# A change to a kernel

A Trainium2 kernel in raw Bass. Each change is traced through the code before it is run; then its result is given, and at the end why.

## The inputs

From the reference program:

~~~python
kernel_name = 'mk_decoder_preln_d4_seqx_r8_66ca7a'
~~~

The reference program's inputs, by name, type and shape:

~~~text
x: float32 [1, 1024, 128]
ctx_1024: float32 [1, 6404, 128]
mask_SxS_bc0: bool [1024, 1024]
mask_BxSxS2_if1: int32 [1, 1024, 6404]
mask_BxS2_bk0: bool [1, 6404]
mask_BxS2_if0: int32 [1, 6404]
L0_attn_Wq: float32 [128, 128]
L0_attn_Wk: float32 [32, 128]
L0_attn_Wv: float32 [32, 128]
L0_attn_Wp: float32 [128, 128]
L0_attn_q_gain: float32 [16]
L0_xattn_Wq: float32 [128, 128]
L0_xattn_Wk: float32 [128, 128]
L0_xattn_Wv: float32 [128, 128]
L0_xattn_hist_W: float32 [128, 256]
L0_xattn_hist_b: float32 [256]
L0_xattn_hist_ln_g: float32 [256]
L0_xattn_hist_ln_b: float32 [256]
L0_xattn_ctx_W1: float32 [256, 64]
L0_xattn_ctx_b1: float32 [64]
L0_xattn_ctx_W2: float32 [64, 1]
L0_xattn_ctx_b2: float32 [1]
L0_xattn_kg_W1: float32 [256, 128]
L0_xattn_kg_b1: float32 [128]
L0_xattn_kg_ln_g: float32 [128]
L0_xattn_kg_ln_b: float32 [128]
L0_xattn_kg_W2: float32 [128, 144]
L0_xattn_kg_b2: float32 [144]
L0_xattn_proj_W: float32 [128, 128]
L0_xattn_proj_b: float32 [128]
L0_ffn_Wg: float32 [128, 8]
L0_ffn_W1: float32 [8, 128, 256]
L0_ffn_W2: float32 [8, 256, 128]
L1_attn_time_decay: float32 [128]
L1_attn_time_first: float32 [128]
L1_attn_time_mix_k: float32 [1, 1, 128]
L1_attn_time_mix_v: float32 [1, 1, 128]
L1_attn_time_mix_r: float32 [1, 1, 128]
L1_attn_W_key: float32 [128, 128]
L1_attn_W_value: float32 [128, 128]
L1_attn_W_receptance: float32 [128, 128]
L1_attn_W_output: float32 [128, 128]
L1_xattn_Wq: float32 [128, 128]
L1_xattn_Wk: float32 [128, 128]
L1_xattn_Wv: float32 [128, 128]
L1_xattn_Wo: float32 [128, 128]
L1_xattn_bo: float32 [128]
L1_ffn_W1: float32 [128, 512]
L1_ffn_b1: float32 [512]
L1_ffn_W2: float32 [512, 128]
L1_ffn_b2: float32 [128]
L2_attn_w_qkv: float32 [384, 128]
L2_attn_w_out: float32 [128, 128]
L2_attn_b_out: float32 [128]
L2_attn_proj: float32 [8, 16, 128]
L2_xattn_q_w: float32 [128, 128]
L2_xattn_q_b: float32 [128]
L2_xattn_kv_w: float32 [128, 256]
L2_xattn_kv_b: float32 [256]
L2_xattn_proj_w: float32 [128, 128]
L2_xattn_proj_b: float32 [128]
L2_ffn_gate_w: bfloat16 [32, 128]
L2_ffn_bias: float32 [32]
L2_ffn_W1: bfloat16 [32, 128, 64]
L2_ffn_W3: bfloat16 [32, 128, 64]
L2_ffn_W2: bfloat16 [32, 64, 128]
L2_ffn_sw1: bfloat16 [64, 128]
L2_ffn_sw3: bfloat16 [64, 128]
L2_ffn_sw2: bfloat16 [128, 64]
L3_attn_Wq: float32 [4, 128, 128]
L3_attn_Wk: float32 [4, 128, 128]
L3_attn_Wv: float32 [4, 128, 128]
L3_attn_Wg: float32 [4, 128, 128]
L3_attn_Wo: float32 [4, 128, 128]
L3_attn_W1: float32 [4, 128, 256]
L3_attn_W2: float32 [4, 256, 128]
L3_attn_ln_scale: float32 [128]
L3_attn_ln_bias: float32 [128]
L3_attn_gn_scale: float32 [4, 128]
L3_attn_gn_bias: float32 [4, 128]
L3_xattn_Wk: float32 [128, 128]
L3_xattn_bk: float32 [128]
L3_xattn_Wv: float32 [128, 128]
L3_xattn_bv: float32 [128]
L3_xattn_Wq: float32 [128, 128]
L3_xattn_bq: float32 [128]
L3_xattn_Woff: float32 [80, 128]
L3_xattn_boff: float32 [80]
L3_xattn_Wo: float32 [128, 128]
L3_xattn_bo: float32 [128]
L3_ffn_W1: float32 [8, 128, 512]
L3_ffn_b1: float32 [8, 512]
L3_ffn_W2: float32 [8, 512, 128]
L3_ffn_b2: float32 [8, 128]
~~~

## The kernel

This version passes the check below. Parts that the changes do not touch are left out, as marked.

~~~python
from contextlib import ExitStack
import concourse.bass as bass
from concourse import mybir
P = 128
T = 1024
NT = T // P
D = 128
H = 16
HD = D // H
S = 6404
KT = (S + P - 1) // P
SP = KT * P
BANK = 512
NBANK = 8
# ... lines 15 to 30 left out
    def step(self, ins):
        ins.then_inc(self.sem, 1)
        self.n += 1
        self.eng.wait_ge(self.sem, self.base + self.n)
# ... lines 35 to 44 left out
    def sb(self, name, shape, dt=F32):
# ... lines 46 to 64 left out
def mid(ap, n):
    return ap.unsqueeze(1).to_broadcast([ap.shape[0], n, ap.shape[1]])
# ... lines 67 to 70 left out
    def sb(self, name, shape, dt=F32):
# ... lines 72 to 80 left out
    k.wT = {n: k.sb("wT_" + n, [P, r]) for n, r in sw}
# ... lines 82 to 92 left out
        wide = {"L2_ffn_gate_w": 0, "L2_ffn_sw1": 1, "L2_ffn_sw3": 2}
# ... lines 94 to 143 left out
        stats = s.sb("stats", [P, NT, 6])
        both = s.sb("both", [P, NT, 2])
        var = s.sb("var", [P, NT])
        dev = s.sb("dev", [P, NT])
        inv = s.sb("inv", [P, NT])
# ... lines 149 to 209 left out
def row(k, name, n, at=0):
    return k.dram[name][at:at + n].partition_broadcast(P)
def project(k, srcT, tiles, w, n, dst, bias=None, act=None):
# ... lines 213 to 216 left out
        product = s.sem("product")
# ... lines 218 to 258 left out
        product = s.sem("product")
# ... lines 260 to 278 left out
def experts(k, E, F, w1, w2, func, gate=None, b1=None, b2=None, beside=None):
    nc = k.nc
    FC = F // P
    with Stage(nc) as s:
        hid = s.sb("hid", [P, 2, FC, T])
        up = s.sem("up")
# ... lines 285 to 352 left out
def relu_ffn(k):
    dr = k.dram
    F = 512
    FC = F // P
    with Stage(k.nc) as s:
        w1 = s.sb("w1", [P, F])
# ... lines 359 to 367 left out
def floor(o, nc, out, a, tmp):
    o.step(nc.vector.tensor_scalar(out[:], a[:], ROUND, -ROUND, ALU.add, ALU.add))
    o.step(nc.vector.tensor_tensor(tmp[:], out[:], a[:], ALU.is_gt))
    o.step(nc.vector.tensor_tensor(out[:], out[:], tmp[:], ALU.subtract))
# ... lines 372 to 376 left out
        self.raw = s.sb("mask_raw", [P, 3, S], I32)
# ... lines 378 to 392 left out
        wide = S // 4
# ... lines 394 to 403 left out
    def step(self, dve, ins):
        ins.then_inc(self.order, 1)
        self.steps += 1
        dve.wait_ge(self.order, self.steps)
# ... lines 408 to 415 left out
def choice_ffn(k, kept_in):
    nc, dr = k.nc, k.dram
    E, F = 8, 256
    FC = F // P
# ... lines 420 to 424 left out
        w1 = s.sb("w1", [P, E, F])
# ... lines 426 to 528 left out
        fall = s.sb("fall", [P, T])
# ... lines 530 to 541 left out
        product = s.sem("product")
# ... lines 543 to 624 left out
            product = g.sem("product")
# ... lines 626 to 654 left out
            qk = g.sem("qk")
# ... lines 656 to 658 left out
            scores = g.sem("scores")
# ... lines 660 to 679 left out
                def weigh(h):
                    pe.wait_ge(prod_ready, h + 1)
                    if h >= 1:
                        pe.wait_ge(done, h)
                    for t in range(NT):
                        last = nc.tensor.matmul(k.ps[:, 6, t * 32:t * 32 + HW + 1], prod[:, t, :], v1[:, t, h, :],
                                                start=True, stop=True)
                    last.then_inc(sums, 1)
# ... lines 688 to 751 left out
def routed_ffn(k):
    nc, dr = k.nc, k.dram
    E, F, TOP = 32, 64, 4
# ... lines 755 to 763 left out
            raw = g.sb("raw", [P, 3, E * F], BF16)
            before = g.sb("before", [P, P])
# ... lines 766 to 771 left out
            scores = g.sb("scores", [P, NT, E])
# ... lines 773 to 780 left out
            wide = g.sem("wide")
# ... lines 782 to 845 left out
            hid = g.sb("hid", [P, 2, T])
# ... lines 847 to 851 left out
            product = g.sem("product")
# ... lines 853 to 926 left out
SLOT = 64
# ... lines 928 to 1191 left out
HALVES = 2 * PAIRS
# ... lines 1193 to 1239 left out
    half = pieces()
# ... lines 1241 to 1273 left out
        nothing = s.sb("nothing", [P, BANK], mybir.dt.uint8)
# ... lines 1275 to 1465 left out
            def weigh(e):
                _, h, i = e
                ts = range(2 * i, min(2 * i + 2, KT))
                if i == 0:
                    pe.wait_ge(values_loaded[h % 2], 64 * (h // 2 + 1))
                    if h:
                        pe.wait_ge(sums_taken, h)
                pe.wait_ge(probs_ready, h * KT + ts[-1] + 1)
                for t in ts:
                    for first in range(2):
                        at = 32 * (2 * first + t % 2)
                        last = nc.tensor.matmul(k.ps[at:at + PAIR, 4, :], vstack[:, h % 2, first, t, :],
                                                probs[:, (h * KT + t) % slots, first, :],
                                                start=(t < 2), stop=(t >= KT - 2), skip_group_check=True)
                last.then_inc(weighed, 1)
# ... lines 1481 to 1620 left out
            scaled = g.sem("scaled")
# ... lines 1622 to 1715 left out
        mine = chunks_of(h + 2) if h + 2 < HALVES else []
# ... lines 1717 to 1870 left out
            def weigh(e):
                _, h, i = e
                p, b = divmod(h, 2)
                n = tiles_of(b)
                if i == 0 and h:
                    pe.wait_ge(sums_taken, h)
                pe.wait_ge(probs_ready, 2 * unit_at[h, 2 * i + 1] + 2)
                for t in (2 * i, 2 * i + 1):
                    q0 = first_column(b, t)
                    for a in range(2):
                        at = 32 * (2 * a + t % 2)
                        last = nc.tensor.matmul(k.ps[at:at + HD + 1, 3, q0:], vstack[:, p // 2, t, :],
                                                probs[:, unit_at[h, t] % slots, a, q0:],
                                                start=(t < 2), stop=(t >= n - 2), skip_group_check=True)
                last.then_inc(weighed, 1)
# ... lines 1886 to 1948 left out
                elif e[0] == "weigh" and e[2] == tiles_of(e[1] % 2) // 2 - 1:
# ... lines 1950 to 2017 left out
        inv = s.sb("inv", [P, NT])
# ... lines 2019 to 2043 left out
def ternary_attention(k):
    nc, dr = k.nc, k.dram
    KVH = 4
    KVD = KVH * HD
    N = D + 2 * KVD
    names = [("Wq", D), ("Wk", KVD), ("Wv", KVD), ("Wp", D)]
    with Stage(nc) as s:
        wT = s.sb("wT", [P, N + D], BF16)
# ... lines 2052 to 2064 left out
            inv = g.sb("inv", [P, 4])
# ... lines 2066 to 2111 left out
            var = g.sb("var", [P, NT, H + KVH])
            turn1 = g.sb("turn1", [P, NT, D + KVD])
            t1 = g.sb("t1", [P, NT, H, HD // 2])
            t2 = g.sb("t2", [P, NT, H, HD // 2])
            order = g.sem("order")
            product = g.sem("product")
# ... lines 2118 to 2171 left out
            product = g.sem("product")
# ... lines 2173 to 2187 left out
def context_kernels(k, kern, beside):
    nc, dr = k.nc, k.dram
    C, F = 2 * D, 64
# ... lines 2191 to 2194 left out
        w1 = s.sb("w1", [P, 2, F])
# ... lines 2196 to 2218 left out
            var = g.sb("var", [P, KT])
            order = g.sem("order")
            weights_ready = g.sem("weights_ready")
            product = g.sem("product")
# ... lines 2223 to 2272 left out
            hid = g.sb("hid", [F, 2, BANK])
            scaled = g.sem("scaled")
# ... lines 2275 to 2279 left out
            up = g.sem("up")
# ... lines 2281 to 2453 left out
ROWS_IN, ROWS_OUT = 32, 30
WINDOW = 4 * ROWS_OUT
# ... lines 2456 to 2484 left out
            product = g.sem("product")
# ... lines 2486 to 2585 left out
        scores = s.sem("scores")
# ... lines 2587 to 2668 left out
            def weigh(u, ts):
                pe.wait_ge(turned_kept, 2 * kept_before[u + 1] - (1 if 0 in ts else 0))
                if 0 in ts:
                    pe.wait_ge(cleared, 5)
                    if u:
                        pe.wait_ge(done, u)
                for t in ts:
                    for j in range(4):
                        last = nc.tensor.matmul(k.ps[32 * j:32 * j + HD + 1, 7, 0:P], v[:, t, 4 * (u % 4) + j, :],
                                                powerT[:, u % 2, t, j].rearrange("p i r -> p (i r)"),
                                                start=(t == 0), stop=(t == NT - 1), skip_group_check=True)
                if NT - 1 in ts:
                    last.then_inc(weighed, 1)
# ... lines 2682 to 2845 left out
class Tally:
    def __init__(self):
        self.at = {}
    def add(self, *name):
        assert name not in self.at
        self.at[name] = len(self.at) + 1
    def __call__(self, *name):
# ... lines 2853 to 2865 stand in the diff
            out.append(("expert", (half, e)))
            if half == 0 and e % 2 == 1:
                out.append(("post", CHUNK + e // 2))
        out.append(("finish", half))
    return out
def last_tallies():
    by_pe, by_act, by_dve = Tally(), Tally(), Tally()
    for kind, n in last_steps():
        if kind == "chain":
# ... lines 2875 to 2888 stand in the diff
            for e in ("hT3", "qpT", "qp", "off"):
                by_pe.add(e, n)
        elif kind == "prepare":
            for e in ("var5", "h5", "hT5", "bucket"):
                by_dve.add(e, n)
            by_act.add("dev5", n)
            by_pe.add("hT5", n)
# ... lines 2896 to 2927 left out
def layers_and_samples(k):
# ... lines 2929 to 2931 left out
    W = CHUNK * P
    by_pe, by_act, by_dve = last_tallies()
    steps = last_steps()
    lines_of = k.table_dram.rearrange("r (h c) -> (r h) c", h=H)
    with Stage(nc) as s:
        table = s.sb("table", [P, 2, NT, 8])
        within = s.sb("within", [P, RH * P])
        powers_in = s.sb("powers_in", [P, 2 * RH])
        blocks = s.sb("blocks", [P, P + 1])
        grow = s.sb("grow", [P, P])
        head_of = s.sb("head_of", [P, RH])
        ln = s.sb("ln", [P, 2])
        raw = s.sb("raw", [P, LAYERS, 4, D])
        wo = s.sb("wo", [P, LAYERS, D])
        gn = s.sb("gn", [P, 2, LAYERS])
        w1 = s.sb("w1", [P, LAYERS, RF])
        w2 = s.sb("w2", [P, LAYERS, RF // P, D])
        bq = s.sb("bq", [P, D])
        bq_col = s.sb("bq_col", [P, 1])
        bo = s.sb("bo", [P, D])
        boff = s.sb("boff", [P, HN])
        where = s.sb("where", [P, NT, HN])
        head_row = s.sb("head_row", [P, HN])
# ... lines 2955 to 2983 left out
        turn_c = s.sb("turn_c", [P, NT, RW])
        turn_s = s.sb("turn_s", [P, NT, 2, RW // 2])
        parity = s.sb("parity", [P, 2])
        free = s.sb("free", [P, KT])
        few = s.sb("few", [P, 4])
        X = s.sb("X", [P, CHUNK, D])
        hb = s.sb("hb", [P, CHUNK, D])
        hTc = s.sb("hTc", [P, W])
        stats = s.sb("stats", [P, CHUNK, 6])
        both = s.sb("both", [P, CHUNK, 2])
        var = s.sb("var", [P, CHUNK])
        dev = s.sb("dev", [P, CHUNK])
        inv = s.sb("inv", [P, CHUNK])
        t1 = s.sb("t1", [P, CHUNK, 2 * D])
        t2 = s.sb("t2", [P, CHUNK, 2 * D])
        rot = s.sb("rot", [P, CHUNK, 2 * D])
        rin = s.sb("rin", [P, CHUNK, D])
        vpar = s.sb("vpar", [P, CHUNK * 2 * D + 2 * RW])
        siluT = s.sb("siluT", [P, W])
        eps = s.sb("eps", [P, 1])
        idle = s.sb("idle", [P, BANK], BF16)
        kqT = k.hT[:, 0:2 * W]
        qv = s.sb("qv", [P, 2, W])
        kvm = s.sb("kvm", [P, CHUNK, D])
        state = s.sb("state", [P, LAYERS, CHUNK + 1, D])
        prod = s.sb("prod", [P, CHUNK, RH * P])
        carried = s.sb("carried", [P, W])
        rawT = s.sb("rawT", [P, W])
        sq = kvm[:].rearrange("p t d -> p (t d)")
        spread_T = hb[:].rearrange("p t d -> p (t d)")
        yT = s.sb("yT", [P, W])
        hid = t1[:].rearrange("p t n -> p (t n)")
        qpT = s.sb("qpT", [P, W])
        qp = k.h
        room = t2[:].rearrange("p t n -> p (t n)")
        pos, a, b = (room[:, j * CHUNK * HN:(j + 1) * CHUNK * HN].rearrange("p (t m) -> p t m", t=CHUNK) for j in range(3))
        c_ = rot[:].rearrange("p t n -> p (t n)")[:, 0:CHUNK * HN].rearrange("p (t m) -> p t m", t=CHUNK)
        index = s.sb("index", [P, NT, HN], U32)
        frac = s.sb("frac", [P, 2, NT, HN])
# ... lines 3023 to 3036 left out
        bucket_wide, bucketT, mixed, gated_out = kvm, rawT, carried, siluT
        tensor_done = s.sem("tensor_done")
        scalar_done = s.sem("scalar_done")
        vector_done = s.sem("vector_done")
        counted = s.sem("counted")
        spread = s.sem("spread")
        order = s.sem("order")
# ... lines 3044 to 3057 stand in the diff
                    nc.gpsimd.indirect_dma_start(line[:, t % 4, j, :], None, lines_of,
# ... lines 3059 to 3066 stand in the diff
                if c == 0 or i >= LAYERS // 2:
                    for _ in range(n):
                        nc.tensor.matmul(k.ps[:, bank, :], k.ident16[:], idle[:], start=True, stop=True)
            def all_heads(j):
# ... lines 3071 to 3105 stand in the diff
                                                        qv[rows, :, j * P:(j + 1) * P], start=True, stop=True)
                        last.then_inc(tensor_done, 1)
                    def weigh(j):
                        for a in range(2):
                            last = nc.tensor.matmul(k.ps[:, 4 + 2 * (j % 2), :], vpar[:, (2 * j + a) * D:(2 * j + a + 1) * D],
                                                    prod[:, j, :].rearrange("p (g a n) -> p g a n", a=2, n=P)[:, :, a, :],
# ... lines 3112 to 3118 stand in the diff
                    pe.wait_ge(vector_done, by_dve("qv", c, i))
# ... lines 3120 to 3174 stand in the diff
                pe.wait_ge(vector_done, by_dve("sampled", t))
                nc.tensor.transpose(k.ps[:, 5, 0:P], attended[:], k.ident[:]).then_inc(tensor_done, 1)
                pe.wait_ge(vector_done, by_dve("sT", t))
                nc.tensor.matmul(k.ps[:, 5, P:2 * P], attT[:], k.wT[n + "Wo"][:], start=True, stop=True).then_inc(tensor_done, 1)
            def down(half, e):
                if e >= 2:
                    pe.wait_ge(vector_done, by_dve("gated", half, e - 2))
                for c in range(HASH_F // P):
                    pe.wait_ge(scalar_done, by_act("relu", half, e, c))
# ... lines 3184 to 3186 left out
            def prepare(half):
                pe.wait_ge(vector_done, by_dve("h5", half))
                turn_tiles(4, hb).then_inc(tensor_done, 1)
            def expert(half, e):
                if e == 0:
                    pe.wait_ge(vector_done, by_dve("hT5", half))
                for c in range(HASH_F // P):
                    if e:
                        pe.wait_ge(scalar_done, by_act("relu", half, e - 1, c))
                    nc.tensor.matmul(k.ps[:, c, :], hw1[:, e, c * P:(c + 1) * P], hTc[:], start=True, stop=True).then_inc(tensor_done, 1)
# ... lines 3197 to 3203 left out
            def finish(half):
                down(half, HASHED - 1)
                pe.wait_ge(vector_done, by_dve("acc", half))
                turn_tiles(4, mixed[:].rearrange("p (t n) -> p t n", n=P)).then_inc(tensor_done, 1)
            pe.wait_ge(counted, 1)
            nc.tensor.matmul(k.ps[:, 5, 0:1], k.ones[:], few[:, 0:1], start=True, stop=True).then_inc(spread, 1)
# ... lines 3210 to 3218 left out
                else:
                    finish(m)
        @block.scalar
# ... lines 3222 to 3257 stand in the diff
                    if e >= 2:
                        act.wait_ge(tensor_done, by_pe("narrow", half, e - 2))
# ... lines 3260 to 3275 left out
        def _(dve):
            o = InOrder(dve, order)
            def centre(src, dst, stats, both, var, dev, inv, at, width):
# ... lines 3279 to 3287 stand in the diff
                return nc.vector.tensor_scalar(dst[:, j, :], src[j], both[:, j, 0:1], inv[:, j:j + 1], ALU.subtract, ALU.mult)
            def heads(ap):
                return ap.rearrange("p t (h d) -> p t h d", d=RW)
            def members(ap, odd):
                return ap.rearrange("p t (h f two) -> p t h f two", two=2, f=RW // 2)[:, :, :, :, odd]
            def grown(c, i, j):
# ... lines 3294 to 3328 stand in the diff
                def gathered_heads(j):
                    mine = slice(j * P, (j + 1) * P)
                    dve.wait_ge(tensor_done, by_pe(f"pv{j}", c, i))
                    for g in range(4):
                        rows = slice(32 * g, 32 * g + 32)
                        o.step(nc.vector.tensor_tensor(rawT[rows, mine], k.ps[rows, 4 + 2 * (j % 2), g * P:(g + 1) * P],
# ... lines 3335 to 3341 stand in the diff
                                                          in1=rawT[:, half], op0=ALU.mult, op1=ALU.mult))
                    nc.vector.scalar_tensor_tensor(out=yT[:, half], in0=rawT[:, half], scalar=gn[:, 1, i:i + 1],
                                                   in1=siluT[:, half], op0=ALU.add, op1=ALU.mult).then_inc(vector_done, 1)
                dve.wait_ge(tensor_done, by_pe("scores0", c, i))
# ... lines 3346 to 3402 stand in the diff
                wide = [P, HN, 2 * HD]
                by_head = score[:].rearrange("p (h j) -> p h j", h=H)
                o.step(nc.vector.tensor_tensor(near[:], line[:, t % 4, :, 0:2 * HD], bc(frac[:, 0, t, :], wide), ALU.mult))
                nc.vector.tensor_tensor(far[:], line[:, t % 4, :, 2 * HD:LINE], bc(frac[:, 1, t, :], wide), ALU.mult).then_inc(vector_done, 1)
                dve.wait_ge(vector_done, by_dve("used", t))
                o.step(nc.vector.tensor_tensor(near[:], near[:], far[:], ALU.add))
                q = qp[:, t, :].rearrange("p (h d) -> p h d", h=H).unsqueeze(2).to_broadcast([P, H, NEAR, HD])
# ... lines 3410 to 3414 left out
                nc.vector.tensor_tensor(by_head, by_head, bc(top[:], [P, H, NEAR]), ALU.subtract).then_inc(vector_done, 1)
                dve.wait_ge(scalar_done, by_act("exp", t))
# ... lines 3417 to 3421 left out
                nc.vector.tensor_reduce(attended[:].rearrange("p (h d) -> p h d", h=H),
                                        weighted[:].rearrange("p (h j) d -> p h d j", h=H), AX.X, ALU.add).then_inc(vector_done, 1)
                dve.wait_ge(tensor_done, by_pe("sT", t))
                nc.vector.tensor_copy(attT[:], k.ps[:, 5, 0:P]).then_inc(vector_done, 1)
                mine = k.x[:, t, :]
                dve.wait_ge(tensor_done, by_pe("ao", t))
                o.step(nc.vector.tensor_tensor(mine, mine, k.ps[:, 5, P:2 * P], ALU.add))
                o.step(nc.vector.tensor_tensor(mine, mine, bo[:], ALU.add))
            def prepare(half):
                mine = [k.x[:, CHUNK * half + j, :] for j in range(CHUNK)]
# ... lines 3432 to 3520 left out
            product = f.sem("product")
# ... lines 3522 to 3595 left out
        k.ps = k.ctx.enter_context(nc.psum_tensor("ps", [P, NBANK, BANK], F32))
# ... lines 3597 to 3626 left out
    pos = np.arange(T, dtype=f)
    def rotation(width):
        inv = (1.0 / f(10000.0) ** (np.arange(0, width, 2, dtype=f) / f(width))).astype(f)
        ang = pos[:, None] * inv[None, :]
        both = np.stack([np.cos(ang), np.sin(ang)]).astype(f)
# ... lines 3632 to 3638 left out
    blocks = (i[:, None] // 16 == i[None, :] // 16).astype(f)
# ... lines 3640 to 3651 left out
    where = (np.arange(NT)[None, :, None] * P + i[:, None, None] + np.tile(np.arange(-3, 2), H)[None, None, :]).astype(f)
# ... lines 3653 to 3668 left out
~~~

## The check

Each version is built for the chip and then run in the instruction-level simulator with its race detector on. The run must end, and the outputs must be finite and agree with the reference within bounds. A version can fail by a data race, a semaphore race, a deadlock, NaN or inf, wrong values, a read of memory that it has not written, or a refusal by the build. The simulator fills memory that was never written with NaN and refuses most reads of bytes that still belong to an earlier tile.

## Change 1, to the kernel above

~~~diff
--- before.py
+++ after.py
@@ -2853,13 +2853,15 @@
         return self.at[name]
 CHUNK = 4
 CHUNKS_OF_T = NT // CHUNK
+WIDTHS = [2, 3, 3]
+STARTS = [0, 2, 5]
 LAYERS, RH, RW, RF = 4, 8, 16, 256
 HASHED, HASH_F = 8, 512
 NEAR = 5
 HN = H * NEAR
 LINE = 4 * HD
 def last_steps():
-    out = [("chain", c) for c in range(CHUNKS_OF_T)] + [("post", t) for t in range(CHUNK)]
+    out = [("chain", 0), ("chain", 1), ("post", 0), ("post", 1), ("chain", 2), ("post", 2), ("post", 3)]
     for half in range(CHUNKS_OF_T):
         out.append(("prepare", half))
         for e in range(HASHED):
@@ -2875,14 +2877,19 @@
             by_dve.add("var", n)
             by_act.add("dev", n)
             for i in range(LAYERS):
+                absent = {2: ("prod2", "prod3", "y2", "y3", "yT1", "dev2b", "scores1", "pv2", "pv3", "norm1"),
+                          3: ("prod3", "y3", "pv3"), 4: ()}[WIDTHS[n]]
                 for e in ("var1", "h1", "hT1", "rotq", "rotk", "rin", "qv", "qin", "state", "prod0", "prod1", "y0", "prod2", "prod3",
                           "y1", "y2", "yT0", "y3", "yT1", "var3", "h2", "hT2"):
-                    by_dve.add(e, n, i)
+                    if e not in absent:
+                        by_dve.add(e, n, i)
                 for e in ("dev1", "even", "odd", "silu", "kq", "dev2a", "dev2b", "dev3", "hid"):
-                    by_act.add(e, n, i)
+                    if e not in absent:
+                        by_act.add(e, n, i)
                 for e in ("hT1", "proj", "v", "g", "turns", "kv", "scores0", "carried", "pv0", "scores1", "pv1", "pv2", "norm0", "pv3",
                           "norm1", "wo", "hT2", "up", "down"):
-                    by_pe.add(e, n, i)
+                    if e not in absent:
+                        by_pe.add(e, n, i)
             for e in ("var4", "h3", "hT3", "qpT", "index"):
                 by_dve.add(e, n)
             by_act.add("dev4", n)
@@ -3044,14 +3051,14 @@
         gathered = [s.sem(f"gathered{i}") for i in range(4)]
         block = s.block()
         def slot(c, j):
-            return (CHUNK * c + j) % (CHUNK + 1)
+            return (STARTS[c] + j) % (CHUNK + 1)
         def pair(ap):
             return ap.rearrange("p (t n) -> p t n", n=P)
         @block.gpsimd
         def _(pool):
             for t in range(NT):
-                if t % CHUNK == 0:
-                    pool.wait_ge(vector_done, by_dve("index", t // CHUNK))
+                if t in STARTS:
+                    pool.wait_ge(vector_done, by_dve("index", STARTS.index(t)))
                 if t >= 4:
                     pool.wait_ge(vector_done, by_dve("used", t - 4))
                 for j in range(HN):
@@ -3059,8 +3066,8 @@
                                                  bass.IndirectOffsetOnAxis(ap=index[:, t, j:j + 1], axis=0)).then_inc(gathered[t % 4], 16)
         @block.tensor
         def _(pe):
-            def turn_tiles(bank, src):
-                for j in range(CHUNK):
+            def turn_tiles(bank, src, width=CHUNK):
+                for j in range(width):
                     last = nc.tensor.transpose(k.ps[:, bank, j * P:(j + 1) * P], src[:, j, :], k.ident[:])
                 return last
             def between(c, i, n, bank=5):
@@ -3071,35 +3078,37 @@
                 both = vpar[:, 2 * j * D:2 * (j + 1) * D + 2 * RW].rearrange("p (a n) -> p a n", a=2)[:, :, 0:D]
                 return both.rearrange("p a (g n) -> p g a n", n=2 * RW)[:, :, :, 0:RW]
             def chain(c):
+                width = WIDTHS[c]
+                wide = width * P
                 for i in range(LAYERS):
                     if (c, i) != (0, 0):
                         between(c, i, 12)
                     pe.wait_ge(vector_done, by_dve("h1", c, i))
-                    turn_tiles(4, hb).then_inc(tensor_done, 1)
+                    turn_tiles(4, hb, width).then_inc(tensor_done, 1)
                     between(c, i, 2)
                     pe.wait_ge(vector_done, by_dve("hT1", c, i))
-                    for j in range(CHUNK):
+                    for j in range(width):
                         last = nc.tensor.matmul(k.ps[:, j // 2, 2 * P * (j % 2):2 * P * (j % 2 + 1)], hTc[:, j * P:(j + 1) * P],
                                                 raw[:, i, 0:2, :].rearrange("p m d -> p (m d)"), start=True, stop=True)
                     last.then_inc(tensor_done, 1)
-                    for j in range(CHUNK):
+                    for j in range(width):
                         last = nc.tensor.matmul(k.ps[:, 2, j * P:(j + 1) * P], hTc[:, j * P:(j + 1) * P], raw[:, i, 2, :],
                                                 start=True, stop=True)
                     last.then_inc(tensor_done, 1)
-                    nc.tensor.matmul(k.ps[:, 3, :], raw[:, i, 3, :], hTc[:], start=True, stop=True).then_inc(tensor_done, 1)
+                    nc.tensor.matmul(k.ps[:, 3, 0:wide], raw[:, i, 3, :], hTc[:, 0:wide], start=True, stop=True).then_inc(tensor_done, 1)
                     between(c, i, 2)
                     for m, bank, made in ((0, 4, "rotq"), (1, 6, "rotk")):
                         pe.wait_ge(vector_done, by_dve(made, c, i))
-                        for j in range(CHUNK):
+                        for j in range(width):
                             last = nc.tensor.transpose(k.ps[:, bank, j * P:(j + 1) * P], rot[:, j, m * D:(m + 1) * D], k.ident[:])
                     last.then_inc(tensor_done, 1)
                     pe.wait_ge(vector_done, by_dve("rin", c, i))
                     pe.wait_ge(scalar_done, by_act("odd", c, i))
-                    for j in range(CHUNK):
+                    for j in range(width):
                         last = nc.tensor.matmul(k.ps[:, 7, j * P:(j + 1) * P], rin[:, j, :], all_heads(j), start=True, stop=True)
                     last.then_inc(tensor_done, 1)
                     def scores(two):
-                        for j in (2 * two, 2 * two + 1):
+                        for j in range(2 * two, min(2 * two + 2, width)):
                             for g in range(4):
                                 rows = slice(32 * g, 32 * g + 32)
                                 last = nc.tensor.matmul(k.ps[:, g, 2 * P * (j % 2):2 * P * (j % 2 + 1)], kqT[rows, j * P:(j + 1) * P],
@@ -3112,7 +3121,8 @@
                                                     start=(a == 0), stop=(a == 1))
                         last.then_inc(tensor_done, 1)
                     def norm(two):
-                        nc.tensor.matmul(k.ps[:, 5, 2 * P * two:2 * P * (two + 1)], blocks[:, 0:P], sq[:, 2 * P * two:2 * P * (two + 1)],
+                        half = slice(2 * P * two, min(2 * P * (two + 1), wide))
+                        nc.tensor.matmul(k.ps[:, 5, half], blocks[:, 0:P], sq[:, half],
                                          start=True, stop=True).then_inc(tensor_done, 1)
                     pe.wait_ge(scalar_done, by_act("silu", c, i))
                     pe.wait_ge(scalar_done, by_act("kq", c, i))
@@ -3120,55 +3130,60 @@
                     scores(0)
                     pe.wait_ge(vector_done, by_dve("qin", c, i))
                     pe.wait_ge(vector_done, by_dve("state", c, i))
-                    for j in range(CHUNK):
+                    for j in range(width):
                         last = nc.tensor.matmul(k.ps[:, 7, j * P:(j + 1) * P], state[:, i, slot(c, j), :],
                                                 kqT[:, W + j * P:W + (j + 1) * P], start=True, stop=True)
                     last.then_inc(tensor_done, 1)
                     pe.wait_ge(vector_done, by_dve("prod0", c, i))
                     weigh(0)
                     pe.wait_ge(vector_done, by_dve("prod1", c, i))
-                    scores(1)
+                    if width > 2:
+                        scores(1)
                     weigh(1)
-                    pe.wait_ge(vector_done, by_dve("y0", c, i))
-                    pe.wait_ge(vector_done, by_dve("prod2", c, i))
-                    weigh(2)
-                    pe.wait_ge(vector_done, by_dve("prod3", c, i))
+                    if width > 2:
+                        pe.wait_ge(vector_done, by_dve("y0", c, i))
+                        pe.wait_ge(vector_done, by_dve("prod2", c, i))
+                        weigh(2)
+                    if width > 3:
+                        pe.wait_ge(vector_done, by_dve("prod3", c, i))
                     pe.wait_ge(vector_done, by_dve("y1", c, i))
                     norm(0)
-                    weigh(3)
+                    if width > 3:
+                        weigh(3)
                     between(c, i, 4, bank=0)
-                    pe.wait_ge(vector_done, by_dve("y3", c, i))
-                    norm(1)
+                    if width > 2:
+                        pe.wait_ge(vector_done, by_dve(f"y{width - 1}", c, i))
+                        norm(1)
                     between(c, i, 3, bank=0)
-                    for j in range(CHUNK):
+                    for j in range(width):
                         if j % 2 == 0:
                             pe.wait_ge(vector_done, by_dve(f"yT{j // 2}", c, i))
                         last = nc.tensor.matmul(k.ps[:, 1, j * P:(j + 1) * P], yT[:, j * P:(j + 1) * P], wo[:, i, :], start=True, stop=True)
                     last.then_inc(tensor_done, 1)
                     between(c, i, 12)
                     pe.wait_ge(vector_done, by_dve("h2", c, i))
-                    turn_tiles(3, hb).then_inc(tensor_done, 1)
+                    turn_tiles(3, hb, width).then_inc(tensor_done, 1)
                     between(c, i, 2)
                     pe.wait_ge(vector_done, by_dve("hT2", c, i))
                     for m in range(2):
-                        last = nc.tensor.matmul(k.ps[:, m, :], w1[:, i, m * P:(m + 1) * P], hTc[:], start=True, stop=True)
+                        last = nc.tensor.matmul(k.ps[:, m, 0:wide], w1[:, i, m * P:(m + 1) * P], hTc[:, 0:wide], start=True, stop=True)
                     last.then_inc(tensor_done, 1)
                     between(c, i, 2)
                     pe.wait_ge(scalar_done, by_act("hid", c, i))
-                    for j in range(CHUNK):
+                    for j in range(width):
                         for m in range(2):
                             last = nc.tensor.matmul(k.ps[:, 2, j * P:(j + 1) * P], hid[:, m * W + j * P:m * W + (j + 1) * P], w2[:, i, m, :],
                                                     start=(m == 0), stop=(m == 1))
                     last.then_inc(tensor_done, 1)
                 pe.wait_ge(vector_done, by_dve("h3", c))
-                turn_tiles(3, hb).then_inc(tensor_done, 1)
+                turn_tiles(3, hb, width).then_inc(tensor_done, 1)
                 pe.wait_ge(vector_done, by_dve("hT3", c))
-                nc.tensor.matmul(k.ps[:, 4, 0:W], k.wT[n + "Wq"][:], hTc[:], start=True, stop=True).then_inc(tensor_done, 1)
-                for j in range(CHUNK):
+                nc.tensor.matmul(k.ps[:, 4, 0:wide], k.wT[n + "Wq"][:], hTc[:, 0:wide], start=True, stop=True).then_inc(tensor_done, 1)
+                for j in range(width):
                     last = nc.tensor.matmul(k.ps[:, 1, j * P:(j + 1) * P], hTc[:, j * P:(j + 1) * P], k.wT[n + "Wq"][:], start=True, stop=True)
                 last.then_inc(tensor_done, 1)
                 pe.wait_ge(vector_done, by_dve("qpT", c))
-                for j in range(CHUNK):
+                for j in range(width):
                     last = nc.tensor.matmul(k.ps[:, 2, j * HN:(j + 1) * HN], qpT[:, j * P:(j + 1) * P], k.wT[n + "Woff"][:], start=True, stop=True)
                 last.then_inc(tensor_done, 1)
             def post(t):
@@ -3222,36 +3237,38 @@
         def _(act):
             def root(dst, src, at):
                 act.wait_ge(vector_done, at)
-                nc.scalar.activation(dst[:], src[:], ACT.Sqrt).then_inc(scalar_done, 1)
+                nc.scalar.activation(dst, src, ACT.Sqrt).then_inc(scalar_done, 1)
             def chain(c):
-                root(dev, var, by_dve("var", c))
+                width = WIDTHS[c]
+                wide = width * P
+                root(dev[:, 0:width], var[:, 0:width], by_dve("var", c))
                 for i in range(LAYERS):
-                    root(dev, var, by_dve("var1", c, i))
+                    root(dev[:, 0:width], var[:, 0:width], by_dve("var1", c, i))
                     act.wait_ge(tensor_done, by_pe("v", c, i))
                     made = k.ps[:, 2, :].rearrange("p (t g a d) -> p t g a d", g=4, a=2, d=RW)
                     kept = vpar[:, 0:2 * W].rearrange("p (t a g n) -> p t a g n", a=2, g=4, n=2 * RW)
                     for a in range(2):
-                        for j in range(CHUNK):
+                        for j in range(width):
                             last = nc.scalar.copy(kept[:, j, a, :, a * RW:(a + 1) * RW], made[:, j, :, a, :])
                         last.then_inc(scalar_done, 1)
                     act.wait_ge(tensor_done, by_pe("g", c, i))
-                    nc.scalar.activation(siluT[:], k.ps[:, 3, :], ACT.Silu).then_inc(scalar_done, 1)
+                    nc.scalar.activation(siluT[:, 0:wide], k.ps[:, 3, 0:wide], ACT.Silu).then_inc(scalar_done, 1)
                     act.wait_ge(tensor_done, by_pe("turns", c, i))
-                    nc.scalar.copy(kqT[:, 0:W], k.ps[:, 6, :]).then_inc(scalar_done, 1)
-                    for two in range(2):
-                        half = slice(2 * P * two, 2 * P * (two + 1))
+                    nc.scalar.copy(kqT[:, 0:wide], k.ps[:, 6, 0:wide]).then_inc(scalar_done, 1)
+                    for two in range((width + 1) // 2):
+                        half = slice(2 * P * two, min(2 * P * (two + 1), wide))
                         act.wait_ge(tensor_done, by_pe(f"norm{two}", c, i))
                         nc.scalar.activation(spread_T[:, half], k.ps[:, 5, half], ACT.Sqrt, bias=eps[:, 0:1],
                                              scale=1.0 / RW).then_inc(scalar_done, 1)
-                    root(dev, var, by_dve("var3", c, i))
+                    root(dev[:, 0:width], var[:, 0:width], by_dve("var3", c, i))
                     act.wait_ge(tensor_done, by_pe("up", c, i))
-                    nc.scalar.activation(hid, k.ps[:, 0:2, :].rearrange("p b n -> p (b n)"), ACT.Gelu_apprx_tanh).then_inc(scalar_done, 1)
-                root(dev, var, by_dve("var4", c))
+                    nc.scalar.activation(hid.rearrange("p (b n) -> p b n", b=2)[:, :, 0:wide], k.ps[:, 0:2, 0:wide], ACT.Gelu_apprx_tanh).then_inc(scalar_done, 1)
+                root(dev[:, 0:width], var[:, 0:width], by_dve("var4", c))
             def post(t):
                 act.wait_ge(vector_done, by_dve("shifted", t))
                 nc.scalar.activation(score[:], score[:], ACT.Exp).then_inc(scalar_done, 1)
             def prepare(half):
-                root(dev, var, by_dve("var5", half))
+                root(dev[:], var[:], by_dve("var5", half))
             def expert(half, e):
                 for c in range(HASH_F // P):
                     act.wait_ge(tensor_done, by_pe("widen", half, e, c))
@@ -3279,9 +3296,9 @@
                 for j in range(width):
                     o.step(nc.vector.bn_stats(stats[:, j, :], src[j]))
                     o.step(nc.vector.bn_aggr(both[:, j, :], stats[:, j, :]))
-                nc.vector.tensor_scalar(var[:], both[:, :, 1], 1e-5, None, ALU.add).then_inc(vector_done, 1)
+                nc.vector.tensor_scalar(var[:, 0:width], both[:, 0:width, 1], 1e-5, None, ALU.add).then_inc(vector_done, 1)
                 dve.wait_ge(scalar_done, at)
-                o.step(nc.vector.reciprocal(inv[:], dev[:]))
+                o.step(nc.vector.reciprocal(inv[:, 0:width], dev[:, 0:width]))
                 for j in range(width - 1):
                     o.step(nc.vector.tensor_scalar(dst[:, j, :], src[j], both[:, j, 0:1], inv[:, j:j + 1], ALU.subtract, ALU.mult))
                 j = width - 1
@@ -3294,35 +3311,37 @@
                 return nc.vector.scalar_tensor_tensor(out=state[:, i, slot(c, j + 1), :], in0=state[:, i, slot(c, j), :],
                                                       scalar=blocks[:, P:P + 1], in1=kvm[:, j, :], op0=ALU.mult, op1=ALU.add)
             def retention(c, i):
-                mine = [X[:, j, :] for j in range(CHUNK)]
-                centre(mine, hb, stats, both, var, dev, inv, by_act("dev1", c, i), CHUNK).then_inc(vector_done, 1)
+                width = WIDTHS[c]
+                wide = width * P
+                mine = [X[:, j, :] for j in range(width)]
+                centre(mine, hb, stats, both, var, dev, inv, by_act("dev1", c, i), width).then_inc(vector_done, 1)
                 dve.wait_ge(tensor_done, by_pe("hT1", c, i))
-                nc.vector.tensor_scalar(hTc[:], k.ps[:, 4, 0:W], ln[:, 0:1], ln[:, 1:2], ALU.mult, ALU.add).then_inc(vector_done, 1)
+                nc.vector.tensor_scalar(hTc[:, 0:wide], k.ps[:, 4, 0:wide], ln[:, 0:1], ln[:, 1:2], ALU.mult, ALU.add).then_inc(vector_done, 1)
                 dve.wait_ge(tensor_done, by_pe("proj", c, i))
-                qk = k.ps[:, 0:2, :].rearrange("p b (t n) -> p (b t) n", t=2)
-                ts = slice(CHUNK * c, CHUNK * c + CHUNK)
-                shape = [P, CHUNK, 2 * RH, RW]
-                o.step(nc.vector.tensor_tensor(heads(t1[:]), heads(qk), turn_c[:, ts, :].unsqueeze(2).to_broadcast(shape), ALU.mult))
-                half = [P, CHUNK, 2 * RH, RW // 2]
+                qk = k.ps[:, 0:2, :].rearrange("p b (t n) -> p (b t) n", t=2)[:, 0:width]
+                ts = slice(STARTS[c], STARTS[c] + width)
+                shape = [P, width, 2 * RH, RW]
+                o.step(nc.vector.tensor_tensor(heads(t1[:, 0:width]), heads(qk), turn_c[:, ts, :].unsqueeze(2).to_broadcast(shape), ALU.mult))
+                half = [P, width, 2 * RH, RW // 2]
                 for odd in range(2):
-                    o.step(nc.vector.tensor_tensor(members(t2[:], odd), members(qk, 1 - odd),
+                    o.step(nc.vector.tensor_tensor(members(t2[:, 0:width], odd), members(qk, 1 - odd),
                                                    turn_s[:, ts, odd, :].unsqueeze(2).to_broadcast(half), ALU.mult))
-                nc.vector.tensor_tensor(rot[:, :, 0:D], t1[:, :, 0:D], t2[:, :, 0:D], ALU.add).then_inc(vector_done, 1)
-                nc.vector.tensor_tensor(rot[:, :, D:2 * D], t1[:, :, D:2 * D], t2[:, :, D:2 * D], ALU.subtract).then_inc(vector_done, 1)
+                nc.vector.tensor_tensor(rot[:, 0:width, 0:D], t1[:, 0:width, 0:D], t2[:, 0:width, 0:D], ALU.add).then_inc(vector_done, 1)
+                nc.vector.tensor_tensor(rot[:, 0:width, D:2 * D], t1[:, 0:width, D:2 * D], t2[:, 0:width, D:2 * D], ALU.subtract).then_inc(vector_done, 1)
                 dve.wait_ge(vector_done, by_dve("rotk", c, i))
-                fall = powers_in[:, RH:2 * RH].unsqueeze(1).unsqueeze(3).to_broadcast([P, CHUNK, RH, RW])
-                nc.vector.tensor_tensor(heads(rin[:]), heads(rot[:, :, D:2 * D]), fall, ALU.mult).then_inc(vector_done, 1)
+                fall = powers_in[:, RH:2 * RH].unsqueeze(1).unsqueeze(3).to_broadcast([P, width, RH, RW])
+                nc.vector.tensor_tensor(heads(rin[:, 0:width]), heads(rot[:, 0:width, D:2 * D]), fall, ALU.mult).then_inc(vector_done, 1)
                 dve.wait_ge(tensor_done, by_pe("turns", c, i))
-                o.step(nc.vector.tensor_scalar(qv[:, 0, :], k.ps[:, 4, :], parity[:, 0:1], None, ALU.mult))
-                nc.vector.tensor_scalar(qv[:, 1, :], k.ps[:, 4, :], parity[:, 1:2], None, ALU.mult).then_inc(vector_done, 1)
-                nc.vector.tensor_tensor(pair(kqT[:, W:2 * W]), pair(k.ps[:, 4, :]), mid(grow[:], CHUNK), ALU.mult).then_inc(vector_done, 1)
+                o.step(nc.vector.tensor_scalar(qv[:, 0, 0:wide], k.ps[:, 4, 0:wide], parity[:, 0:1], None, ALU.mult))
+                nc.vector.tensor_scalar(qv[:, 1, 0:wide], k.ps[:, 4, 0:wide], parity[:, 1:2], None, ALU.mult).then_inc(vector_done, 1)
+                nc.vector.tensor_tensor(pair(kqT[:, W:W + wide]), pair(k.ps[:, 4, 0:wide]), mid(grow[:], width), ALU.mult).then_inc(vector_done, 1)
                 dve.wait_ge(tensor_done, by_pe("kv", c, i))
-                o.step(nc.vector.tensor_tensor(kvm[:], pair(k.ps[:, 7, :]), mid(blocks[:, 0:P], CHUNK), ALU.mult))
-                for j in range(CHUNK - 2):
+                o.step(nc.vector.tensor_tensor(kvm[:, 0:width], pair(k.ps[:, 7, 0:wide]), mid(blocks[:, 0:P], width), ALU.mult))
+                for j in range(width - 2):
                     o.step(grown(c, i, j))
-                grown(c, i, CHUNK - 2).then_inc(vector_done, 1)
+                grown(c, i, width - 2).then_inc(vector_done, 1)
                 dve.wait_ge(vector_done, by_dve("state", c, i))
-                o.step(grown(c, i, CHUNK - 1))
+                o.step(grown(c, i, width - 1))
                 def product(j):
                     nc.vector.tensor_tensor(prod[:, j, :].rearrange("p (g n) -> p g n", g=4), k.ps[:, 0:4, 2 * P * (j % 2):2 * P * (j % 2 + 1)],
                                             within[:].rearrange("p (g n) -> p g n", g=4), ALU.mult).then_inc(vector_done, 1)
@@ -3335,7 +3354,7 @@
                                                        carried[rows, mine], ALU.add))
                     nc.vector.tensor_tensor(sq[:, mine], rawT[:, mine], rawT[:, mine], ALU.mult).then_inc(vector_done, 1)
                 def scaled(two):
-                    half = slice(2 * P * two, 2 * P * (two + 1))
+                    half = slice(2 * P * two, min(2 * P * (two + 1), wide))
                     dve.wait_ge(scalar_done, by_act("dev2b" if two else "dev2a", c, i))
                     o.step(nc.vector.reciprocal(spread_T[:, half], spread_T[:, half]))
                     o.step(nc.vector.scalar_tensor_tensor(out=rawT[:, half], in0=spread_T[:, half], scalar=gn[:, 0, i:i + 1],
@@ -3346,57 +3365,64 @@
                 product(0)
                 product(1)
                 dve.wait_ge(tensor_done, by_pe("carried", c, i))
-                o.step(nc.vector.tensor_copy(carried[:], k.ps[:, 7, :]))
+                o.step(nc.vector.tensor_copy(carried[:, 0:wide], k.ps[:, 7, 0:wide]))
                 gathered_heads(0)
-                dve.wait_ge(tensor_done, by_pe("scores1", c, i))
-                product(2)
-                product(3)
+                if width > 2:
+                    dve.wait_ge(tensor_done, by_pe("scores1", c, i))
+                    for j in range(2, width):
+                        product(j)
                 gathered_heads(1)
-                gathered_heads(2)
+                if width > 2:
+                    gathered_heads(2)
                 dve.wait_ge(scalar_done, by_act("silu", c, i))
                 scaled(0)
-                gathered_heads(3)
-                scaled(1)
+                if width > 3:
+                    gathered_heads(3)
+                if width > 2:
+                    scaled(1)
                 dve.wait_ge(tensor_done, by_pe("wo", c, i))
-                o.step(nc.vector.tensor_tensor(X[:], X[:], pair(k.ps[:, 1, :]), ALU.add))
-                centre(mine, hb, stats, both, var, dev, inv, by_act("dev3", c, i), CHUNK).then_inc(vector_done, 1)
+                o.step(nc.vector.tensor_tensor(X[:, 0:width], X[:, 0:width], pair(k.ps[:, 1, 0:wide]), ALU.add))
+                centre(mine, hb, stats, both, var, dev, inv, by_act("dev3", c, i), width).then_inc(vector_done, 1)
                 dve.wait_ge(tensor_done, by_pe("hT2", c, i))
-                nc.vector.tensor_scalar(hTc[:], k.ps[:, 3, 0:W], ln[:, 0:1], ln[:, 1:2], ALU.mult, ALU.add).then_inc(vector_done, 1)
+                nc.vector.tensor_scalar(hTc[:, 0:wide], k.ps[:, 3, 0:wide], ln[:, 0:1], ln[:, 1:2], ALU.mult, ALU.add).then_inc(vector_done, 1)
                 dve.wait_ge(tensor_done, by_pe("down", c, i))
-                o.step(nc.vector.tensor_tensor(X[:], X[:], pair(k.ps[:, 2, :]), ALU.add))
+                o.step(nc.vector.tensor_tensor(X[:, 0:width], X[:, 0:width], pair(k.ps[:, 2, 0:wide]), ALU.add))
             def chain(c):
-                ts = slice(CHUNK * c, CHUNK * c + CHUNK)
-                outer = [k.x[:, CHUNK * c + j, :] for j in range(CHUNK)]
-                o.step(centre(outer, X, stats, both, var, dev, inv, by_act("dev", c), CHUNK))
+                width = WIDTHS[c]
+                wide = width * P
+                ts = slice(STARTS[c], STARTS[c] + width)
+                outer = [k.x[:, STARTS[c] + j, :] for j in range(width)]
+                o.step(centre(outer, X, stats, both, var, dev, inv, by_act("dev", c), width))
                 for i in range(LAYERS):
                     retention(c, i)
-                o.step(nc.vector.tensor_tensor(k.x[:, ts, :], k.x[:, ts, :], X[:], ALU.add))
-                centre(outer, hb, stats, both, var, dev, inv, by_act("dev4", c), CHUNK).then_inc(vector_done, 1)
+                o.step(nc.vector.tensor_tensor(k.x[:, ts, :], k.x[:, ts, :], X[:, 0:width], ALU.add))
+                centre(outer, hb, stats, both, var, dev, inv, by_act("dev4", c), width).then_inc(vector_done, 1)
                 dve.wait_ge(tensor_done, by_pe("hT3", c))
-                nc.vector.tensor_copy(hTc[:], k.ps[:, 3, 0:W]).then_inc(vector_done, 1)
+                nc.vector.tensor_copy(hTc[:, 0:wide], k.ps[:, 3, 0:wide]).then_inc(vector_done, 1)
                 dve.wait_ge(tensor_done, by_pe("qpT", c))
-                nc.vector.tensor_scalar(qpT[:], k.ps[:, 4, 0:W], bq_col[:, 0:1], None, ALU.add).then_inc(vector_done, 1)
+                nc.vector.tensor_scalar(qpT[:, 0:wide], k.ps[:, 4, 0:wide], bq_col[:, 0:1], None, ALU.add).then_inc(vector_done, 1)
                 dve.wait_ge(tensor_done, by_pe("qp", c))
-                o.step(nc.vector.tensor_tensor(qp[:, ts, :], pair(k.ps[:, 1, 0:W]), mid(bq[:], CHUNK), ALU.add))
+                o.step(nc.vector.tensor_tensor(qp[:, ts, :], pair(k.ps[:, 1, 0:wide]), mid(bq[:], width), ALU.add))
                 dve.wait_ge(tensor_done, by_pe("off", c))
-                o.step(nc.vector.tensor_tensor(pos[:], k.ps[:, 2, 0:CHUNK * HN].rearrange("p (t m) -> p t m", t=CHUNK),
-                                               mid(boff[:], CHUNK), ALU.add))
-                o.step(nc.vector.tensor_tensor(pos[:], pos[:], where[:, ts, :], ALU.add))
-                o.step(nc.vector.tensor_scalar(a[:], pos[:], few[:, 2:3], None, ALU.mult))
-                floor(o, nc, b, a, c_)
-                o.step(nc.vector.scalar_tensor_tensor(out=pos[:], in0=b[:], scalar=few[:, 3:4], in1=pos[:], op0=ALU.mult, op1=ALU.add))
-                o.step(nc.vector.tensor_scalar(a[:], pos[:], few[:, 1:2], 0.0, ALU.mult, ALU.is_lt))
-                o.step(nc.vector.scalar_tensor_tensor(out=pos[:], in0=a[:], scalar=few[:, 1:2], in1=pos[:], op0=ALU.mult, op1=ALU.add))
-                o.step(nc.vector.tensor_scalar(pos[:], pos[:], 1.0 / (S - 1), 2.0, ALU.mult, ALU.mult))
-                o.step(nc.vector.tensor_scalar(pos[:], pos[:], -1.0, 1.0, ALU.add, ALU.add))
-                o.step(nc.vector.tensor_scalar(pos[:], pos[:], float(S), -1.0, ALU.mult, ALU.add))
-                o.step(nc.vector.tensor_scalar(pos[:], pos[:], 0.5, None, ALU.mult))
-                floor(o, nc, b, pos, c_)
-                o.step(nc.vector.tensor_tensor(frac[:, 1, ts, :], pos[:], b[:], ALU.subtract))
-                o.step(nc.vector.tensor_scalar(b[:], b[:], -2.0, float(S), ALU.max, ALU.min))
-                o.step(nc.vector.tensor_scalar(b[:], b[:], 2.0, float(H), ALU.add, ALU.mult))
-                o.step(nc.vector.tensor_tensor(b[:], b[:], mid(head_row[:], CHUNK), ALU.add))
-                nc.vector.tensor_copy(index[:, ts, :], b[:]).then_inc(vector_done, 1)
+                at, up, dn, tmp = (v[:, 0:width] for v in (pos, a, b, c_))
+                o.step(nc.vector.tensor_tensor(at, k.ps[:, 2, 0:width * HN].rearrange("p (t m) -> p t m", t=width),
+                                               mid(boff[:], width), ALU.add))
+                o.step(nc.vector.tensor_tensor(at, at, where[:, ts, :], ALU.add))
+                o.step(nc.vector.tensor_scalar(up, at, few[:, 2:3], None, ALU.mult))
+                floor(o, nc, dn, up, tmp)
+                o.step(nc.vector.scalar_tensor_tensor(out=at, in0=dn, scalar=few[:, 3:4], in1=at, op0=ALU.mult, op1=ALU.add))
+                o.step(nc.vector.tensor_scalar(up, at, few[:, 1:2], 0.0, ALU.mult, ALU.is_lt))
+                o.step(nc.vector.scalar_tensor_tensor(out=at, in0=up, scalar=few[:, 1:2], in1=at, op0=ALU.mult, op1=ALU.add))
+                o.step(nc.vector.tensor_scalar(at, at, 1.0 / (S - 1), 2.0, ALU.mult, ALU.mult))
+                o.step(nc.vector.tensor_scalar(at, at, -1.0, 1.0, ALU.add, ALU.add))
+                o.step(nc.vector.tensor_scalar(at, at, float(S), -1.0, ALU.mult, ALU.add))
+                o.step(nc.vector.tensor_scalar(at, at, 0.5, None, ALU.mult))
+                floor(o, nc, dn, at, tmp)
+                o.step(nc.vector.tensor_tensor(frac[:, 1, ts, :], at, dn, ALU.subtract))
+                o.step(nc.vector.tensor_scalar(dn, dn, -2.0, float(S), ALU.max, ALU.min))
+                o.step(nc.vector.tensor_scalar(dn, dn, 2.0, float(H), ALU.add, ALU.mult))
+                o.step(nc.vector.tensor_tensor(dn, dn, mid(head_row[:], width), ALU.add))
+                nc.vector.tensor_copy(index[:, ts, :], dn).then_inc(vector_done, 1)
                 o.step(nc.vector.tensor_scalar(frac[:, 0, ts, :], frac[:, 1, ts, :], -1.0, 1.0, ALU.mult, ALU.add))
             def post(t):
                 dve.wait_ge(gathered[t % 4], 16 * HN * (t // 4 + 1))
~~~

### Trace

1. The diff in order.
   - Constants: `WIDTHS = [2, 3, 3]`, `STARTS = [0, 2, 5]`. `last_steps` now gives chain 0, chain 1, post 0, post 1, chain 2, post 2, post 3.
   - `last_tallies`: `absent` removes names per width from the three counters of `tensor_done`, `scalar_done` and `vector_done`.
   - `slot`: start of the state ring of five slots.
   - gpsimd: waits on `index` at t = 0, 2, 5.
   - PE: `width`/`wide` loops, banks 0 to 7. `scores(1)`, `weigh(2)`, `weigh(3)`, `norm(1)` become conditional, and the wait before `norm(1)` changes from `y3` to `y{width - 1}`.
   - ACT: slices of `dev`, `var`, `vpar`, `siluT`, `kqT`, `spread_T`, `hid`; the `norm` loop runs `(width + 1) // 2` times.
   - DVE: slices throughout, conditional products and `gathered_heads`, and views `at, up, dn, tmp`.

2. Counters against issue order. For width 2, DVE issues prod0, prod1, y0, y1, yT0, var3; the list minus the absent names gives the same. For width 3 it issues prod0, prod1, y0, prod2, y1, y2, yT0, yT1; the list without prod3 and y3 matches. PE at width 3 issues scores0, carried, pv0, scores1, pv1, pv2, norm0, norm1, wo, which is the list without pv3. At width 2 it issues scores0, carried, pv0, pv1, norm0, wo, also matching. ACT at width 2 runs one norm pass, so only `dev2b` goes; at width 3, (3+1)//2 = 2 passes keep both. The counters agree.

3. State ring. Chain 0 starts at 0: it reads slots 0, 1 and writes 1, 2. Chain 1 starts at 2: it reads 2, 3, 4 and writes 3, 4, 0. Chain 2 starts at 5 % 5 = 0: it reads 0, 1, 2 and writes 1, 2, 3. Each chain begins at the slot the previous one ended on. At width 2, `range(width - 2)` is empty, `grown(c, i, 0)` signals `state`, and `grown(c, i, 1)` writes the slot beyond those PE reads. Closed by `(STARTS[c] + j) % (CHUNK + 1)`.

4. Gathers. t = 0, 1 need chain 0's `index`; t = 2, 3, 4 need chain 1's; t = 5 to 7 need chain 2's. `if t in STARTS` waits at exactly 0, 2, 5. t = 4 also waits `used` 0, which post 0 raises before chain 2; t = 5 waits index 2 and used 1, and neither depends on gather 5. Is there a cycle? Post 0 needs only gather 0, so none appears.

5. Interleaved posts. Post writes bank 5 after `sampled`, and DVE finishes its `ao` read before chain 2's DVE work. Chain 2 at i = 0 does not issue idle matmuls, since `c == 0 or i >= LAYERS // 2` is false; its first bank 5 write is `norm(0)`, behind `y1`. The aliases of `near`, `far` and `weighted` are in omitted lines, so whether they cover data kept across chains cannot be settled.

6. Slices and shapes. `qk` has four rows of 256 columns cut to `[:, 0:width]`; width 3 takes bank 0 and half of bank 1, which `k.ps[:, j // 2, 2 * P * (j % 2)...]` wrote. `hid` is 2 × 512 viewed with b = 2; ACT fills 0:wide of each half and PE reads `m * W + j * P` for j < width. `hTc[:, 0:wide]` is written before each read. At width 3 the last `half` is 256:384, written by `y2` in both `rawT` and `sq`. No unwritten read is found here.

7. Early PSUM banks at width 3. `scores(1)` overwrites banks 0 to 3 after `prod1`, so DVE's products 0 and 1 are done. `weigh(2)` overwrites bank 4 after `y0`, whose DVE reads of pv0 in bank 4 precede it. `between(c, i, 4, bank=0)` follows a wait on `prod2`, the last product. At width 2 the last product is `prod1`, also waited. These close.

8. Bank 5 at width 3. PE waits `y1`, then `norm(0)` writes `k.ps[:, 5, 0:256]` and raises norm0. ACT waits `norm0` and reads `k.ps[:, 5, 0:256]` with Sqrt, raising `dev2a`. PE goes on to `between(..., bank=0)`, waits `by_dve(f"y{width - 1}")` = y2, and `norm(1)` writes `k.ps[:, 5, 256:384]`. What orders the ACT read before that write?

9. Before the change the wait was on `y3`. DVE issued `scaled(0)` before `gathered_heads(3)`, and `scaled(0)` begins with `dve.wait_ge(scalar_done, by_act("dev2a"...))`. So y3 implied that ACT had left bank 5. Now at width 3 DVE issues `gathered_heads(1)`, `gathered_heads(2)`, then the silu wait and `scaled(0)`. y2 is raised before DVE waits for `dev2a`. `gathered_heads(2)` waits only for pv2, which PE issued before `norm(0)`. Hence y2 does not imply norm0, still less dev2a.

10. Is there another order? PE's `scalar_done` waits in that layer are `odd`, `silu` and `kq`, all before dev2a. No PE wait between `norm(0)` and `norm(1)` names ACT. The idle matmuls at bank 0 are only delay, and for c = 1, i = 0 none are issued. The columns are disjoint, but the Trainium skill's PSUM page says TensorE writing and ScalarE reading one bank and quadrant at once collide even at disjoint columns. Both accesses cover all 128 partitions. The pair is unordered in every layer of chains 1 and 2.

11. Width 2 and later uses. Chain 0 has no `norm(1)`. `between(c, i, 12)` on bank 5 follows `wo`, whose yT waits imply dev2a, and dev2b at width 3. Only `norm(1)` at width 3 is exposed.

12. Weighing. Counters, ring, gathers and shapes hold. The lost order between ACT's first bank 5 read and PE's `norm(1)` is first met in chain 1, layer 0. DVE's work for y2 takes several stepped instructions, so the overlap in time may be narrow, but no semaphore orders the two. The forecast is a PSUM bank conflict reported as a data race. The remaining doubt is whether the detector flags disjoint columns that happen not to overlap in time.

Verdict before the run: it fails with a data race (chance of passing: 14 in 100).

### Result

The version failed with a data race.

~~~text
PsumBankConflict: PSUM bank conflict (core 0): PE WRITE(ps) and the earlier Activation READ(ps) both use PSUM bank 5, partitions 0-31, and nothing orders them: the earlier instruction is Activation instruction #3270 and engine PE is only synchronized with Activation instructions through #3269.
Prior Instruction I-64801 : ACT Activation wait:S[tensor_done_1]>=77 out=[dt.float32@hb_1_set:[[512, 128], [1, 256]]] in=[dt.float32@ps_set+2560:[[4096, 128], [1, 256]], dt.float32@eps_1_set:[[1, 128], [1, 1]], 0.0625, 0] func=ActivationFunctionType.Sqrt  update:S[scalar_done_1]++1
Current Instruction I-63638 :  PE Matmult wait:S[vector_done_1]>=90 out=[dt.float32@ps_set+2816:[[4096, 128], [1, 128]]] in=[dt.float32@kvm_1_set+256:[[512, 128], [1, 128]], dt.float32@blocks_1_set:[[129, 128], [1, 128]]] start_tensor_calc=True stop_tensor_calc=True tile_size=(128, 128) tile_position=(0, 0)  update:S[tensor_done_1]++1
~~~

## Trying a fix

Steps 8 to 10 found this fault. Activation's Sqrt, behind `tensor_done` 77, is the chain 1, layer 0 read after norm0; the PE matmul behind `vector_done` 90, which is y2, is `norm(1)`. Both use bank 5, and only `dev2a` can order them.

~~~diff
--- before.py
+++ after.py
@@ -3154,4 +3154,5 @@
                     if width > 2:
                         pe.wait_ge(vector_done, by_dve(f"y{width - 1}", c, i))
+                        pe.wait_ge(scalar_done, by_act("dev2a", c, i))
                         norm(1)
                     between(c, i, 3, bank=0)
~~~

The count `dev2a` is raised by the very Sqrt that reads bank 5, so PE writes the bank only afterwards. That Sqrt needs norm0, which PE has already issued, so the wait closes no cycle and leaves every tally as it was. The width 2 chain never reaches it. The other printed bank reuses keep their waits. What remains is a second fault behind this one, likely in the left-out aliases used by the posts that now precede chain 2. Chance of passing: 80 in 100.

The patched version passed the check.

The run confirms that the added wait removes the reported conflict; the patched version was not run on a chip. The patch cures the fault and keeps the whole change. It gives up the overlap of `norm(1)`, and of any idle matmuls right after it, with ACT's first bank 5 read. "only `dev2a` can order them" is too strong: a PE wait for `yT0` would too, since `scaled(0)` raises it after waiting for dev2a.

## Why change 1 failed

The Trainium skill's PSUM page gives the rule: two engines on one PSUM bank and quadrant need an order, whichever columns they touch. The old y3 wait gave it, since DVE ran `gathered_heads(3)` after `scaled(0)`.

A chip would be exposed too: that page measures `PSUM_COLLISION` and wrong reads for such a pair when the two overlap in time. Whether they overlap here was not run.

The trace in hindsight. Steps 8 and 9 decided it, and the message confirms the pair.

Step 10 is false in one count: "PE's `scalar_done` waits in that layer are `odd`, `silu` and `kq`". There are four; PE also waits for `by_act("hid", c, i)`, after `norm(1)`, so the finding stands.

The result settles step 12's doubt: the checker flagged disjoint columns, and its message gives the missing order, not an overlap in time, as the ground. Step 5 left the aliases of `near`, `far` and `weighted` open on omitted lines; the patched version, with only the added wait, met no fault there in the simulator.

To carry over. When a pipeline over tiles is shortened and a wait moves from the last tile's event to an earlier one, check which other engine's PSUM access, read or write, the old event implied through the issue order of the engine that raised it. Compare by bank and quadrant, not by column.
